# A change to a kernel

A Trainium2 kernel in Tile for eight cores. Each change is traced through the code before it is run; then its result is given, and at the end why.

## The inputs

From the reference program:

~~~python
kernel_name = 'mk_hybrid_d1_jaxref_r8_6d8276'
~~~

The reference program's inputs, by name, type and shape, before any split over the cores:

~~~text
L0_attn_a_x: bfloat16 [4, 1024, 256]
L0_attn_a_W_rvk: bfloat16 [768, 256]
L0_attn_a_W_out: bfloat16 [256, 256]
L0_attn_a_time_decay: bfloat16 [256]
L0_attn_a_time_first: bfloat16 [256]
L0_attn_b_wq: bfloat16 [256, 256]
L0_attn_b_bq: bfloat16 [256]
L0_attn_b_wk: bfloat16 [256, 256]
L0_attn_b_bk: bfloat16 [256]
L0_attn_b_wv: bfloat16 [256, 256]
L0_attn_b_bv: bfloat16 [256]
L0_attn_b_wg: bfloat16 [256, 256]
L0_attn_b_bg: bfloat16 [256]
L0_attn_b_wo: bfloat16 [256, 256]
L0_attn_b_bo: bfloat16 [256]
L0_attn_b_gn_w: bfloat16 [256]
L0_attn_b_gn_b: bfloat16 [256]
L0_attn_b_gamma: bfloat16 [16]
L0_ffn_router_w: bfloat16 [256, 64]
L0_ffn_router_bias: bfloat16 [64]
L0_ffn_wg: bfloat16 [64, 256, 64]
L0_ffn_wu: bfloat16 [64, 256, 64]
L0_ffn_wd: bfloat16 [64, 64, 256]
L0_ffn_swg: bfloat16 [2, 256, 256]
L0_ffn_swu: bfloat16 [2, 256, 256]
L0_ffn_swd: bfloat16 [2, 256, 256]
~~~

## The kernel

This version passes the check below.

~~~python
import contextlib
import heapq
import itertools
import numpy as np
import concourse.bass as bass
import concourse.tile as tile
from concourse import mybir
BF = mybir.dt.bfloat16
HF = mybir.dt.float16
F32 = mybir.dt.float32
ALU = mybir.AluOpType
ACTF = mybir.ActivationFunctionType
AX = mybir.AxisListType
NB = 4
E = 64
NBLK = 36
GRP = 4
NG = NBLK // GRP
EPS = 1e-5
BIG = -1.0e38
def input_shard_spec():
    return {"L0_attn_a_x": (None, ("core_a", "core_b", "hbm"), None)}
def _const_table():
    p = np.arange(128)
    t = np.arange(128)
    bm = (p[:, None] // 16 == t[None, :] // 16).astype(np.float32)
    hm = (p[:, None] // 16 == np.arange(8)[None, :]).astype(np.float32)
    m2 = ((p[:, None] % 32) // 16 == np.arange(2)[None, :]).astype(np.float32)
    rev = (127 - p)[:, None].astype(np.float32)
    up = (t + 1)[None, :].repeat(128, 0).astype(np.float32)
    dif = np.maximum(t[None, :] - p[:, None], 0).astype(np.float32)
    return np.concatenate([bm, hm, m2, rev, up, dif], axis=1)
def _rank_table():
    rt = np.zeros((8, 128, 16), np.float32)
    for r in range(8):
        for j in range(8):
            rt[r, :, j] = 128.0 * (r - 1 - j) if j < r else 0.0
            rt[r, :, 8 + j] = 0.0 if j < r else BIG
    return rt
SETS = {ACTF.Exp: "natural_log_exp_and_others", ACTF.Ln: "natural_log_exp_and_others", ACTF.Silu: "silu_and_others"}
DWELL = {SETS[ACTF.Exp]: 1.0, SETS[ACTF.Silu]: 3.0}
class _Clock:
    def __init__(self):
        self.now = self.fin = 0.0
        self.eng = {"PE": 0.0, "ACT": 0.0, "DVE": 0.0, "Pool": 0.0}
        self.w = {}
        self.table = None
        self.switched = self.dma = 0.0
        self.first = None
    @staticmethod
    def region(ap):
        dims = [list(d) for d in ap.ap]
        lo = ap.offset % dims[0][0] if dims[0][0] else 0
        return ap.tensor.name, lo, lo + sum((n - 1) * abs(st) for st, n in dims[1:]) + 1
    def ready(self, ap):
        name, lo, hi = self.region(ap)
        return max([t for a, b, t in self.w.get(name, ()) if a < hi and lo < b], default=0.0)
    def mark(self, ap, t):
        name, lo, hi = self.region(ap)
        old = [e for e in self.w.get(name, ()) if not (lo <= e[0] and e[1] <= hi)]
        self.w[name] = old + [(lo, hi, t)]
        self.fin = max(self.fin, t)
    def operands(self, args, kw):
        outs = [kw[k] for k in ("out", "accum_out") if kw.get(k) is not None]
        rest = list(args)
        if "out" not in kw:
            outs.insert(0, rest.pop(0))
        reads = [a for a in rest + [v for k, v in kw.items() if k not in ("out", "accum_out")] if hasattr(a, "tensor") and hasattr(a, "ap")]
        return outs, reads
    def cost(self, eng, op, args, kw):
        outs, reads = self.operands(args, kw)
        def size(a):
            return int(np.prod([d[1] for d in list(a.ap)[1:]] or [1]))
        n = max([size(outs[0])] + ([size(reads[0])] if "reduce" in op or op in ("max", "bn_stats") else []))
        two = all(mybir.dt.size(a.dtype) == 2 for a in outs[:1] + reads[:2])
        ps = any(a.tensor.name.startswith(("p", "acc")) for a in outs[:1] + reads[:2])
        if eng == "PE":
            c, hop = 0.066 * n / 128, 0.2
        elif eng == "ACT":
            vec = any(hasattr(kw.get(k), "tensor") for k in ("bias", "scale"))
            c, hop = (0.09 + 1.56e-3 * n if vec else 0.06 + 0.84e-3 * n), 0.2
            f = args[2] if op == "activation" else None
            if f in SETS and SETS[f] != self.table:
                c += 1.29
        elif eng == "DVE":
            if op == "reciprocal":
                c = 0.07 + 6.25e-3 * n
            elif op == "tensor_tensor_scan":
                c = 0.12 + 2e-3 * n
            else:
                vec = any(hasattr(kw.get(k), "tensor") for k in ("scalar", "scalar1", "scalar2"))
                flat = all(d[0] != 0 for a in reads for d in list(a.ap)[1:])
                fast = (two or op in ("tensor_scalar", "tensor_copy")) and (not ps or (two and op == "tensor_copy")) and flat and not vec
                c = 0.07 + n / (1920 if fast else 960) + (0.055 if vec else 0.0)
            hop = 0.14
        else:
            c = (0.16 if op == "tensor_scalar" else 0.1) + n * {"memset": 0.85e-3, "tensor_scalar": 1.6e-3, "affine_select": 0.95e-3}.get(op, 2.05e-3 if two else 2.4e-3)
            if kw.get("op") == ALU.pow:
                c += 0.4
            hop = 0.16
        return c, hop
    def issue(self, eng, op, args, kw):
        outs, reads = self.operands(args, kw)
        c, hop = self.cost(eng, op, args, kw)
        self.first = self.first or eng
        start = max([self.now, self.eng[eng]] + [self.ready(a) for a in reads])
        if op == "activation" and args[2] in SETS and SETS[args[2]] != self.table:
            self.table = SETS[args[2]]
            self.switched = start + 1.29
        self.eng[eng] = start + c
        for o in outs:
            self.mark(o, start + c + hop)
class _Eng:
    def __init__(self, eng, name, clk):
        self.eng, self.name, self.clk = eng, name, clk
    def __getattr__(self, op):
        real = getattr(self.eng, op)
        def run(*args, **kw):
            if op == "activation" and args[2] in SETS and SETS[args[2]] != self.clk.table:
                self.eng.preload_act_table_set(SETS[args[2]])
            r = real(*args, **kw)
            self.clk.issue(self.name, op, args, kw)
            return r
        return run
def kernel(tc, ins, outs):
    nc = tc.nc
    I = {k.replace("L0_", ""): v for k, v in ins.items()}
    out = outs[0]
    clk = _Clock()
    V, S, G, T = (_Eng(e, n, clk) for e, n in ((nc.vector, "DVE"), (nc.scalar, "ACT"), (nc.gpsimd, "Pool"), (nc.tensor, "PE")))
    id_d = nc.inline_tensor(np.eye(128, dtype=np.float16), name="cident")
    rmp_d = nc.inline_tensor((127 - np.arange(128))[None, :].repeat(128, 0).astype(np.float32), name="crmp")
    tab_d = nc.inline_tensor(_const_table(), name="ctab")
    rt_d = nc.inline_tensor(_rank_table(), name="crank")
    comb_d = [nc.dram_tensor(f"combd{i}", [2, 32, 128], HF, kind="Internal") for i in range(2 * NB)]
    with contextlib.ExitStack() as st:
        cst = st.enter_context(tc.tile_pool(name="cst", bufs=1))
        wrk = st.enter_context(tc.tile_pool(name="wrk", bufs=2))
        ps = st.enter_context(tc.tile_pool(name="ps", bufs=1, space=bass.MemoryType.PSUM))
        def ct(shape, dt, name):
            return cst.tile(shape, dt, name=name)
        def wt(shape, dt, name, bufs=None, tag=None):
            if bufs is None:
                bufs = 4 if int(np.prod(shape[1:])) <= 32 else 2
            return wrk.tile(shape, dt, tag=tag or name, name=name, bufs=bufs)
        def pbig():
            return ps.tile([128, 2, 256], F32, tag="ab", name="pab", bufs=3)
        def phalf(tag):
            return ps.tile([128, 2, 2, 128], HF, tag=tag, name="pt_" + tag, bufs=3)
        carx = [ct([128, 8, 2, 3], F32, f"carx{b}") for b in range(NB)]
        kvx = [ct([128, 8, 2, 16], F32, f"kvx{b}") for b in range(NB)]
        stx = [ct([128, 8, 2, 2], F32, f"stx{b}") for b in range(NB)]
        obuf = [ct([128, 8, 256], BF, f"obuf{b}") for b in range(NB)]
        pid_s = nc.sync.partition_id()
        xin = ct([128, NB, 256], BF, "xin")
        xsrc = I["attn_a_x"][:, :, :].rearrange("b p d -> p b d")
        nc.sync.dma_start(out=xin[:, 0:1, :], in_=xsrc[:, 0:1, :])
        ident = ct([128, 128], HF, "ident")
        nc.scalar.dma_start(out=ident[:], in_=id_d[:, :])
        arena = [ct([128, 1028], F32, f"arena{i}") for i in range(4)]
        wrvk = arena[2][:, 0:768].bitcast(BF).rearrange("p (a c) -> p a c", a=6)
        wsrc = I["attn_a_W_rvk"][:, :].rearrange("(a p) c -> p a c", p=128)
        nc.sync.dma_start(out=wrvk[:, 2:6, :], in_=wsrc[:, 2:6, :])
        nc.scalar.dma_start(out=wrvk[:, 0:2, :], in_=wsrc[:, 0:2, :])
        rt = ct([128, 16], F32, "rt")
        nc.sync.dma_start(out=rt[:], in_=rt_d[bass.ds(pid_s, 1)].rearrange("o p c -> (o p) c"))
        td = ct([128, 2], BF, "td")
        tf = ct([128, 2], BF, "tf")
        with nc.allow_non_contiguous_dma(reason="tiny"):
            nc.scalar.dma_start(out=td[:], in_=I["attn_a_time_decay"][:].rearrange("(g p) -> p g", p=128))
            nc.scalar.dma_start(out=tf[:], in_=I["attn_a_time_first"][:].rearrange("(g p) -> p g", p=128))
        rmp = ct([128, 128], F32, "rmp")
        nc.scalar.dma_start(out=rmp[:], in_=rmp_d[:, :])
        nc.sync.dma_start(out=xin[:, 1:, :], in_=xsrc[:, 1:, :])
        won = arena[1][:, 0:256].bitcast(BF).rearrange("p (a c) -> p a c", a=2)
        nc.scalar.dma_start(out=won, in_=I["attn_a_W_out"][:, :].rearrange("(a p) c -> p a c", p=128))
        rw = ct([128, 2, E], BF, "rw")
        nc.scalar.dma_start(out=rw[:], in_=I["ffn_router_w"][:, :].rearrange("(p k) e -> p k e", k=2))
        rb = ct([128, E], BF, "rb")
        nc.scalar.dma_start(out=rb[:], in_=I["ffn_router_bias"][:].partition_broadcast(128))
        gamb = ct([128, 16], BF, "gamb")
        nc.scalar.dma_start(out=gamb[:], in_=I["attn_b_gamma"][:].partition_broadcast(128))
        tab = ct([128, 395], F32, "tab")
        nc.sync.dma_start(out=tab[:], in_=tab_d[:, :])
        swg = ct([128, 2, 2, 256], BF, "swg")
        swu = ct([128, 2, 2, 256], BF, "swu")
        nc.sync.dma_start(out=swg[:], in_=I["ffn_swg"][:, :, :].rearrange("s (p k) h -> p s k h", k=2))
        nc.sync.dma_start(out=swu[:], in_=I["ffn_swu"][:, :, :].rearrange("s (p k) h -> p s k h", k=2))
        swd = ct([128, 4, 256], BF, "swd")
        nc.sync.dma_start(out=swd[:], in_=I["ffn_swd"][:, :, :].rearrange("s (a p) d -> p (s a) d", p=128))
        wg = [ct([128, 2, 8, 64], BF, f"wg{i}") for i in range(8)]
        wu = [ct([128, 2, 8, 64], BF, f"wu{i}") for i in range(8)]
        wd = [ct([128, 4, 256], BF, f"wd{i}") for i in range(8)]
        for i in range(8):
            for w, n in ((wg, "ffn_wg"), (wu, "ffn_wu")):
                for k in range(2):
                    nc.sync.dma_start(out=w[i][:, k, :, :],
                                      in_=I[n][8 * i:8 * i + 8].rearrange("e (p k) f -> k p e f", k=2)[k])
            nc.sync.dma_start(out=wd[i][:], in_=I["ffn_wd"][8 * i:8 * i + 8].rearrange("(b two) f d -> (two f) b d", two=2))
        bw = {}
        for n in ("wq", "wk", "wv", "wg"):
            bw[n] = ct([128, 2, 256], BF, "b" + n)
            nc.sync.dma_start(out=bw[n][:], in_=I["attn_b_" + n][:, :].rearrange("(p k) c -> p k c", k=2))
        bwo = ct([128, 2, 256], BF, "bwo")
        nc.sync.dma_start(out=bwo[:], in_=I["attn_b_wo"][:, :].rearrange("(g p) c -> p g c", p=128))
        pv = {}
        for n in ("bq", "bk", "bg", "gn_w", "gn_b"):
            pv[n] = ct([128, 2], BF, "pv" + n)
            with nc.allow_non_contiguous_dma(reason="tiny"):
                nc.sync.dma_start(out=pv[n][:], in_=I["attn_b_" + n][:].rearrange("(g p) -> p g", p=128))
        rowb = ct([1, 3, 256], BF, "rowb")
        for i, n in enumerate(("bk", "bv", "bo")):
            nc.sync.dma_start(out=rowb[:, i, :], in_=I["attn_b_" + n][:].unsqueeze(0))
        def vg(name, **kw):
            clk.first = clk.first or "any"
            t = [max(clk.now, clk.eng[e]) + sum(clk.cost(e, name, (), kw)) for e in ("DVE", "Pool")]
            getattr(V if t[0] <= t[1] else G, name)(**kw)
        def table(f):
            while clk.table not in (None, SETS[f]) and clk.now < clk.switched + DWELL[clk.table] - 1e-6:
                yield ("at", clk.switched + DWELL[clk.table])
        nhalf = ct([128, 2], F32, "nhalf")
        G.memset(nhalf[:], -0.5)
        ones1 = ct([1, 128], BF, "ones1")
        G.memset(ones1[:], 1.0)
        identb = ct([128, 128], BF, "identb")
        wdec = ct([128, 2], F32, "wdec")
        wr = ct([128, 2, 128], F32, "wr")
        wD = ct([128, 2, 8], F32, "wD")
        wT = ct([128, 2, 768], BF, "wT")
        vexp = [ct([128, 16, 128], HF, f"vexp{i}") for i in range(2)]
        def setup_a():
            V.tensor_copy(identb[:], ident[:])
            yield 0.0
            for i, a in enumerate((4, 5, 2, 3, 0, 1)):
                pt = ps.tile([128, 2, 128], BF, tag=("pg", "pu")[i % 2], name="ptw", bufs=2)
                for k in range(2):
                    T.transpose(pt[:, k, :], wrvk[:, a, k::2], identb[:])
                (V.tensor_copy if i % 2 else S.copy)(wT[:, :, a * 128:(a + 1) * 128], pt[:])
        def setup_w():
            S.activation(wdec[:], td[:], ACTF.Exp)
            yield 0.0
            V.tensor_scalar(out=wdec[:], in0=wdec[:], scalar1=-1.0, scalar2=None, op0=ALU.mult)
            yield 0.0
            for g in range(2):
                V.tensor_scalar(out=wr[:, g, :], in0=rmp[:], scalar1=wdec[:, g:g + 1], scalar2=None, op0=ALU.mult)
            yield 0.0
            for g in range(2):
                V.scalar_tensor_tensor(out=wD[:, g, :], in0=rt[:, 0:8], scalar=wdec[:, g:g + 1], in1=rt[:, 8:16],
                                       op0=ALU.mult, op1=ALU.add)
        woT = ct([128, 2, 256], BF, "woT")
        def setup_wo():
            for s in range(2):
                pt = ps.tile([128, 2, 128], BF, tag=("pg", "pu")[s], name="ptw", bufs=2)
                for a in range(2):
                    T.transpose(pt[:, a, :], won[:, a, s * 128:(s + 1) * 128], identb[:])
                S.copy(woT[:, s, :], pt[:].rearrange("p a d -> p (a d)"))
        xr = [ct([128, 256], F32, f"xr{b}") for b in range(NB)]
        def layernorm_T(xt, tagp, split, res, ev=None):
            nh = 2 if split else 1
            yield ("acq", "ln")
            nbuf = {"f": 3, "a": 4, "b": 2}[tagp]
            o = [wt([128, 2, 128], HF, tagp + ("xnT", "xlT")[i], nbuf) for i in range(nh)]
            st6 = wt([128, 6], F32, "st6", 4)
            mv = wt([128, 2], F32, "mv", 4)
            rs = wt([128, 1], F32, "rs", 4)
            nb = wt([128, 1], F32, "nb", 4)
            V.bn_stats(out=st6[:], in_=xt)
            V.bn_aggr(out=mv[:], in_=st6[:])
            yield 0.6
            G.tensor_scalar(out=rs[:], in0=mv[:, 1:2], scalar1=EPS, scalar2=None, op0=ALU.add)
            G.tensor_tensor(out=rs[:], in0=rs[:], in1=nhalf[:, 0:1], op=ALU.pow)
            yield 0.9
            V.scalar_tensor_tensor(out=nb[:], in0=mv[:, 0:1], scalar=-1.0, in1=rs[:], op0=ALU.mult, op1=ALU.mult)
            yield 0.2
            xh = wt([128, 256], HF, "lnxh", 4)
            S.activation(xh[:], xt, ACTF.Identity, scale=rs[:, 0:1], bias=nb[:, 0:1])
            if split:
                xn = wt([128, 256], F32, "lnxn", 3)
                vg("tensor_scalar", out=xn[:], in0=xt, scalar1=rs[:, 0:1], scalar2=nb[:, 0:1], op0=ALU.mult, op1=ALU.add)
            yield 0.7
            tag = "ab"
            yield ("acq", tag)
            pt = phalf(tag)
            for k in range(2):
                T.transpose(pt[:, 0, k, :], xh[:, k::2], ident[:])
            if split:
                xl = wt([128, 256], HF, "lnxl", 4)
                vg("tensor_tensor", out=xl[:], in0=xn[:], in1=xh[:], op=ALU.subtract)
            yield 0.6
            V.tensor_copy(o[0][:], pt[:, 0])
            res.append(o)
            if split:
                yield 0.4
                if ev:
                    yield ("set", ev)
                for k in range(2):
                    T.transpose(pt[:, 1, k, :], xl[:, k::2], ident[:])
                yield 0.5
                S.copy(o[1][:], pt[:, 1])
            yield ("rel", tag)
            yield ("rel", "ln")
            yield 0.5
        shared = [t[:] for t in carx + kvx + stx + obuf]
        with tc.collective(replica_groups=[list(range(8))], shared_outs=shared, sems=4 * NB) as cc:
            def gather(i, dst, src):
                t = max(clk.now, clk.ready(src), clk.eng["Pool"])
                clk.eng["Pool"] = t + 0.15
                clk.mark(dst, t + 4.5)
                cc.remote_dma_broadcast_einops(dst, src, remote_sem=cc.sems[i], repeat="R p f -> S p R f")
                cc.wait_inc(cc.sems[i], 16, acquire=[dst])
            clk.mark(wrvk, 3.0)
            clk.mark(rmp[:], 3.0)
            for i, w in enumerate((swg, swu)):
                clk.mark(w[:], 9.0 + 3.0 * i)
            for i in range(8):
                clk.mark(wg[i][:], 14.0 + 3.9 * i)
                clk.mark(wu[i][:], 15.5 + 3.9 * i)
                clk.mark(wd[i][:], 16.5 + 3.9 * i)
            def fl(t):
                return t.rearrange("p a b c -> p a (b c)")
            def stage_a(b):
                r_ = []
                yield from layernorm_T(xin[:, b, :], "a", True, r_)
                xnT = r_[0]
                if b < 3:
                    yield ("wait", ("wT", "wo", "wT")[b])
                else:
                    yield ("wait", ("A", 0))
                a0 = arena[b % 3]
                a1 = vexp[2 - b][:].rearrange("p h n -> p (h n)").bitcast(F32) if b in (1, 2) else arena[3]
                kv = a0[:, 0:512].rearrange("p (s g t) -> p s g t", s=2, g=2)
                ex = a1[:, 0:768].rearrange("p (s g t) -> p s g t", s=3, g=2)
                o = p = a0[:, 512:770].rearrange("p (g t) -> p g t", g=2)
                q = a0[:, 770:1028].rearrange("p (g t) -> p g t", g=2)
                er = wt([128, 2, 128], F32, "er", 3)
                def project(i):
                    yield ("acq", "ab")
                    pk = pbig()
                    for (dst, d0) in (((pk[:, 0, 0:128], 512), (pk[:, 0, 128:256], 640), (pk[:, 1, 0:128], 256),
                                       (pk[:, 1, 128:256], 384)), ((pk[:, 0, 0:128], 0), (pk[:, 0, 128:256], 128)))[i]:
                        for m in range(2):
                            for k in range(2):
                                T.matmul(dst, wT[:, k, d0:d0 + 128], xnT[m][:, k, :], start=(k == 0 and m == 0),
                                         stop=(k == 1 and m == 1))
                    yield 1.0
                    if i == 0:
                        S.copy(kv, pk[:].rearrange("p s (g t) -> p s g t", g=2))
                    else:
                        S.copy(er[:].rearrange("p g t -> p (g t)"), pk[:, 0, :])
                    yield ("rel", "ab")
                    if i == 1:
                        yield 0.0
                        yield from table(ACTF.Exp)
                        S.activation(er[:], er[:], ACTF.Exp)
                        yield 0.0
                        V.tensor_scalar(out=er[:], in0=er[:], scalar1=float(np.exp(17.0)), scalar2=None, op0=ALU.min)
                        yield 0.0
                        yield ("set", ("er", b))
                yield from project(0)
                ks, vs = kv[:, 0], kv[:, 1]
                te = wt([128, 2, 128], F32, "te", 3)
                vg("tensor_tensor", out=te[:], in0=ks, in1=wr[:], op=ALU.add)
                car = wt([128, 2, 3], F32, "car")
                nm = wt([128, 2], F32, "nm")
                V.tensor_reduce(out=nm[:], in_=te[:], axis=AX.X, op=ALU.max, negate=True)
                yield 0.9
                V.tensor_scalar(out=car[:, :, 0], in0=nm[:], scalar1=-1.0, scalar2=None, op0=ALU.mult)
                yield from table(ACTF.Exp)
                for g in range(2):
                    S.activation(te[:, g, :], te[:, g, :], ACTF.Exp, bias=nm[:, g:g + 1], accum_out=car[:, g, 2:3])
                yield 0.8
                junk = wt([128, 128], F32, "junk")
                for g in range(2):
                    V.scalar_tensor_tensor(out=junk[:], in0=te[:, g, :], scalar=1.0, in1=vs[:, g, :], op0=ALU.mult,
                                           op1=ALU.mult, accum_out=car[:, g, 1:2])
                yield 0.5
                yield ("spawn", project(1), clk.now)
                gather(b, carx[b][:].rearrange("p r g s -> p r (g s)"), car[:].rearrange("p g s -> p (g s)"))
                yield 4.0
                cx = carx[b][:]
                tt = wt([128, 2, 8], F32, "cmb_t")
                V.tensor_tensor(out=tt[:], in0=cx[:, :, :, 0].rearrange("p r g -> p g r"), in1=wD[:], op=ALU.add)
                ini = wt([128, 2, 3], F32, "ini")
                om = wt([128, 2], F32, "cmb_o")
                V.tensor_reduce(out=om[:], in_=tt[:], axis=AX.X, op=ALU.max)
                V.tensor_scalar(out=om[:], in0=om[:], scalar1=-1.0e30, scalar2=None, op0=ALU.max)
                V.tensor_tensor(out=tt[:], in0=tt[:], in1=om[:].unsqueeze(2).to_broadcast([128, 2, 8]), op=ALU.subtract)
                yield 0.6
                yield from table(ACTF.Exp)
                S.activation(tt[:], tt[:], ACTF.Exp)
                for g in range(2):
                    V.tensor_tensor_scan(out=o[:, g, 1:], data0=wdec[:, g:g + 1].to_broadcast([128, 128]), data1=ks[:, g, :],
                                         initial=om[:, g:g + 1], op0=ALU.add, op1=ALU.max)
                G.tensor_copy(o[:, :, 0], om[:])
                yield 0.8
                pq = wt([128, 2, 2, 8], F32, "cmb_pq")
                V.tensor_tensor(out=pq[:], in0=cx[:, :, :, 1:3].rearrange("p r g s -> p g s r"),
                                in1=tt[:].unsqueeze(2).to_broadcast([128, 2, 2, 8]), op=ALU.mult)
                V.tensor_reduce(out=ini[:, :, 0:2], in_=pq[:], axis=AX.X, op=ALU.add)
                vg("tensor_tensor", out=ex[:, 1], in0=ks, in1=o[:, :, 1:], op=ALU.subtract)
                vg("tensor_tensor", out=ex[:, 0], in0=o[:, :, 0:128], in1=o[:, :, 1:], op=ALU.subtract)
                for g in range(2):
                    V.scalar_tensor_tensor(out=ex[:, 2, g, :], in0=ks[:, g, :], scalar=tf[:, g:g + 1], in1=o[:, g, 0:128],
                                           op0=ALU.add, op1=ALU.subtract)
                V.tensor_scalar(out=ex[:, 2], in0=ex[:, 2], scalar1=24.0, scalar2=None, op0=ALU.min)
                yield 1.0
                yield from table(ACTF.Exp)
                S.activation(ex[:, 1], ex[:, 1], ACTF.Exp)
                yield 0.5
                G.tensor_copy(q[:, :, 0], ini[:, :, 1])
                for g in range(2):
                    S.activation(ex[:, 0, g], ex[:, 0, g], ACTF.Exp, bias=wdec[:, g:g + 1])
                S.activation(ex[:, 2], ex[:, 2], ACTF.Exp)
                a2, b2, ed = ex[:, 0], ex[:, 1], ex[:, 2]
                bv = te
                vg("tensor_tensor", out=bv[:], in0=b2, in1=vs, op=ALU.mult)
                G.tensor_copy(p[:, :, 0], ini[:, :, 0])
                yield 0.7
                for g in range(2):
                    V.tensor_tensor_scan(out=q[:, g, 1:], data0=a2[:, g, :], data1=b2[:, g, :], initial=ini[:, g, 1:2],
                                         op0=ALU.mult, op1=ALU.add)
                yield 0.8
                for g in range(2):
                    V.tensor_tensor_scan(out=p[:, g, 1:], data0=a2[:, g, :], data1=bv[:, g, :], initial=ini[:, g, 0:1],
                                         op0=ALU.mult, op1=ALU.add)
                den = b2
                num = ed
                vg("tensor_tensor", out=den, in0=q[:, :, 0:128], in1=ed, op=ALU.add)
                vg("tensor_tensor", out=num, in0=ed, in1=vs, op=ALU.mult)
                yield ("wait", ("er", b))
                clk.fin = max(clk.now, clk.ready(den))
                yield 0.0
                V.scalar_tensor_tensor(out=den, in0=er[:], scalar=1.0, in1=den, op0=ALU.add, op1=ALU.mult)
                yield 0.0
                yield from table(ACTF.Ln)
                S.activation(den, den, ACTF.Ln)
                S.activation(den, den, ACTF.Exp, scale=-1.0)
                tden = clk.fin
                clk.fin = max(clk.now, clk.ready(p), clk.ready(num))
                yield 0.0
                vg("tensor_tensor", out=num, in0=num, in1=p[:, :, 0:128], op=ALU.add)
                yield 0.0
                vg("tensor_tensor", out=num, in0=num, in1=er[:], op=ALU.mult)
                yield ("at", tden)
                V.tensor_tensor(out=num, in0=num, in1=den, op=ALU.mult)
                yield 0.0
                y = wt([128, 2, 2, 128], HF, "y")
                S.copy(y[:, 0], num)
                yield 0.5
                vg("tensor_tensor", out=y[:, 1], in0=num, in1=y[:, 0], op=ALU.subtract)
                yield 0.8
                yield ("acq", "ab")
                pp = pbig()
                for m in range(2):
                    for g in range(2):
                        T.matmul(pp[:, 0, :], y[:, m, g, :], woT[:, g, :], start=(g == 0 and m == 0), stop=(g == 1 and m == 1))
                yield 0.7
                V.tensor_tensor(out=xr[b][:], in0=pp[:, 0, :], in1=xin[:, b, :], op=ALU.add)
                yield ("rel", "ab")
                yield ("set", ("A", b))
                yield 0.0
            routed = {}
            def ffn_route(b, which):
                r_ = []
                yield ("acq", "f")
                routed[which, b] = [r_, None]
                yield from layernorm_T(xr[b][:], "f", True, r_, ("xn", which, b))
                xnT = r_[0]
                yield ("acq", "ab")
                pl = ps.tile([128, 256], F32, tag="ab", name="pmisc", bufs=3)
                for m in range(2):
                    for k in range(2):
                        T.matmul(pl[:, 0:E], xnT[m][:, k, :], rw[:, k, :], start=(k == 0 and m == 0), stop=(k == 1 and m == 1))
                yield 0.4
                mx = wt([128, 1], F32, "mx")
                V.tensor_reduce(out=mx[:], in_=pl[:, 0:E], axis=AX.X, op=ALU.max, negate=True)
                lb = wt([128, E], F32, "lb")
                V.tensor_tensor(out=lb[:], in0=pl[:, 0:E], in1=rb[:], op=ALU.add)
                t8 = wt([128, 8], F32, "t8")
                V.max(out=t8[:], in_=lb[:])
                yield 0.4
                ex = wt([128, E], F32, "rex")
                S.copy(ex[:], pl[:, 0:E])
                yield ("rel", "ab")
                yield 0.0
                yield from table(ACTF.Exp)
                S.activation(ex[:], ex[:], ACTF.Exp, bias=mx[:, 0:1])
                if which == 0 and b == 0:
                    yield ("set", "ex")
                yield 0.7
                sm = wt([128, 1], F32, "rsm")
                V.scalar_tensor_tensor(out=ex[:], in0=lb[:], scalar=t8[:, 3:4], in1=ex[:], op0=ALU.is_ge, op1=ALU.mult,
                                       accum_out=sm[:])
                V.reciprocal(sm[:], sm[:])
                cb = wt([128, E], HF, "cb")
                V.tensor_scalar(out=cb[:].rearrange("p (two b) -> p b two", two=2),
                                in0=ex[:].rearrange("p (b two) -> p b two", two=2), scalar1=sm[:, 0:1], scalar2=None, op0=ALU.mult)
                yield 0.8
                yield ("acq", "ab")
                pt = ps.tile([128, 2, 128], HF, tag="ab", name="ptc", bufs=3)
                T.transpose(pt[0:64, 0, :], cb[:], ident[:])
                yield 0.3
                cT = wt([64, 128], HF, "cT")
                V.tensor_copy(cT[:], pt[0:64, 0, :])
                yield ("rel", "ab")
                yield 0.3
                cd = comb_d[which * NB + b]
                dq = nc.sync
                dq.dma_start(out=cd[:, :, :].rearrange("two b t -> (two b) t"), in_=cT[:])
                cBs = []
                clk.dma = max(clk.ready(cT[:]) + 3.4, clk.dma)
                for hf in range(2):
                    cB = wt([128, 16, 128], HF, f"cB{hf}", 3)
                    for i in range(2):
                        dq.dma_start(out=cB[64 * i:64 * i + 64, :, :],
                                     in_=cd[i, 16 * hf:16 * hf + 16].unsqueeze(0).to_broadcast([64, 16, 128]))
                    clk.dma += 1.6
                    clk.mark(cB[:], clk.dma + 2.0)
                    cBs.append((cB, clk.dma + 2.0))
                for hf in range(2):
                    yield ("at", cBs[hf][1])
                    routed[which, b][1] = [c for c, _ in cBs]
                    yield ("set", ("cb", which, b, hf))
            def ffn_all():
                order = [(w, b) for w in range(2) for b in range(NB)]
                groups = [(f, gi) for f in order for gi in range(NG)]
                hid, dead, accs, slots = {}, {}, {}, {"pg": [0.0, 0.0], "pu": [0.0, 0.0]}
                NH = 8
                def group(f, gi, pg, pu, h):
                    if f == (0, 0):
                        yield ("wait", "ex")
                    yield from table(ACTF.Silu)
                    sg = wt([128, GRP, 128], HF, "sg", 3)
                    S.activation(sg[:], pg[:], ACTF.Silu)
                    slots["pg"].append(clk.eng["ACT"] + 0.1)
                    clk.fin = max(clk.fin, clk.ready(pu[:]))
                    yield 0.0
                    V.tensor_tensor(out=h[:], in0=pu[:], in1=sg[:], op=ALU.mult)
                    slots["pu"].append(clk.eng["DVE"] + 0.1)
                    yield 0.0
                    if gi > 0:
                        hf = (gi - 1) // 4
                        yield ("wait", ("cb",) + f + (hf,))
                        cB = routed[f][1][hf]
                        tv, tg = (max(clk.now, clk.eng[e]) for e in ("DVE", "Pool"))
                        eng = G if tg + 1.1 <= tv + 0.335 + 1.5 else V
                        eng.tensor_tensor(out=h[:], in0=h[:], in1=cB[:, 4 * (gi - 1) - 16 * hf:4 * gi - 16 * hf, :], op=ALU.mult)
                        yield 0.0
                    yield ("delay", 0.6)
                    hid[f, gi] = h
                ng = nd = 0
                while nd < len(groups):
                    if nd < len(groups) and groups[nd] in hid and (ng - nd >= 2 or ng == len(groups) or groups[ng][0] != groups[nd][0]):
                        f, gi = groups[nd]
                        h = hid.pop((f, gi))
                        if gi == 0:
                            accs[f] = ps.tile([128, 256], F32, tag="acc", name="acc")
                        for j in range(GRP):
                            rhs = swd[:, j, :] if gi == 0 else wd[gi - 1][:, j, :]
                            T.matmul(accs[f][:], h[:, j, :], rhs, start=(gi == 0 and j == 0), stop=(gi == NG - 1 and j == GRP - 1))
                        nd += 1
                        if gi == NG - 1:
                            (fin1 if f[0] == 0 else fin2)(f[1], accs.pop(f))
                            yield ("later", [("set", ("x",) + f), ("rel", "f")])
                        yield ("at", clk.eng["PE"])
                        continue
                    if (ng < len(groups) and ng - nd < NH and ("xn",) + groups[ng][0] in done
                            and len(slots["pg"]) > ng and len(slots["pu"]) > ng
                            and slots["pg"][ng] <= clk.now + 0.05 and slots["pu"][ng] <= clk.now + 0.45):
                        f, gi = groups[ng]
                        ws = (swg, swu) if gi == 0 else (wg[gi - 1], wu[gi - 1])
                        if max(clk.ready(w[:]) for w in ws) <= clk.now:
                            xnT = routed[f][0][0][0]
                            ng += 1
                            pg = ps.tile([128, GRP, 128], F32, tag="pg", name="pg", bufs=2)
                            pu = ps.tile([128, GRP, 128], F32, tag="pu", name="pu", bufs=2)
                            h = wt([128, GRP, 128], HF, "hid", NH)
                            for dst, w in ((pg, ws[0]), (pu, ws[1])):
                                for j in range(GRP):
                                    for k in range(2):
                                        if gi == 0:
                                            lhsT = w[:, j // 2, k, (j % 2) * 128:(j % 2) * 128 + 128]
                                        else:
                                            lhsT = w[:, k, 2 * j:2 * j + 2, :].rearrange("p e f -> p (e f)")
                                        T.matmul(dst[:, j, :], lhsT, xnT[:, k, :], start=(k == 0), stop=(k == 1))
                                if dst is pg:
                                    tpg = clk.eng["PE"] + 0.2
                                    yield ("at", clk.eng["PE"])
                            yield ("spawn", group(f, gi, pg, pu, h), tpg)
                            yield ("at", clk.eng["PE"])
                            continue
                    yield ("at", clk.now + 0.1)
            bc = {}
            def setup_b():
                hm = tab[:, 128:136]
                lgb = ct([128, 16], F32, "lgb")
                S.activation(lgb[:], gamb[:], ACTF.Ln)
                yield 1.0
                lgm = ct([128, 2, 8], F32, "lgm")
                V.tensor_tensor(out=lgm[:], in0=lgb[:].rearrange("p (g h) -> p g h", g=2),
                                in1=hm.unsqueeze(1).to_broadcast([128, 2, 8]), op=ALU.mult)
                lgc = ct([128, 2], F32, "lgc")
                V.tensor_reduce(out=lgc[:], in_=lgm[:], axis=AX.X, op=ALU.add)
                gpw = ct([128, 16], F32, "gpw")
                V.tensor_scalar(out=gpw[:], in0=lgb[:], scalar1=tab[:, 138:139], scalar2=None, op0=ALU.mult)
                yield 1.0
                S.activation(gpw[:], gpw[:], ACTF.Exp)
                kvw = ct([128, 8, 2], F32, "kvw")
                for g in range(2):
                    V.scalar_tensor_tensor(out=kvw[:, :, g], in0=rt[:, 0:8], scalar=lgc[:, g:g + 1], in1=rt[:, 8:16],
                                           op0=ALU.mult, op1=ALU.add)
                yield 0.5
                S.activation(kvw[:], kvw[:], ACTF.Exp)
                gup = ct([128, 2, 128], HF, "gup")
                for g in range(2):
                    S.activation(gup[:, g, :], tab[:, 139:267], ACTF.Exp, scale=lgc[:, g:g + 1])
                dm = ct([128, 16, 128], HF, "dm")
                for h in range(16):
                    yield from table(ACTF.Exp)
                    S.activation(dm[:, h, :], tab[:, 267:395], ACTF.Exp, scale=lgb[:, h:h + 1])
                    yield 0.0
                yield 1.0
                G.affine_select(out=dm[:], in_=dm[:], pattern=[[0, 16], [1, 128]], compare_op=ALU.is_ge,
                                fill=0.0, base=0, channel_multiplier=-1)
                onesb = ct([128, 128], F32, "onesb")
                V.tensor_scalar(out=onesb[:], in0=tab[:, 0:128], scalar1=1.0 / 128.0, scalar2=None, op0=ALU.mult)
                m2 = ct([128, 2], HF, "m2")
                V.tensor_copy(m2[:], tab[:, 136:138])
                for i in (1, 0):
                    yield ("wait", ("A", 2 - i))
                    G.memset(vexp[i][:], 0.0)
                    yield 0.0
                yield ("set", "B")
                bc.update(gpw=gpw, kvw=kvw, gup=gup, dm=dm, onesb=onesb, m2=m2, vexp=vexp)
            def stage_b(b):
                bm = tab[:, 0:128]
                dm = bc["dm"]
                vexp = bc["vexp"][b % 2]
                r_ = []
                yield from layernorm_T(xr[b][:], "b", False, r_)
                xnT = r_[0]
                sT = arena[1 + b % 2][:, 0:1024].bitcast(HF).rearrange("p (h n) -> p h n", h=16)
                so = wt([128, 2, 8, 16], HF, "so")
                qs = wt([128, 2, 128], HF, "qs")
                gate = wt([128, 2, 128], HF, "gate")
                def kvpart():
                    yield ("acq", "ab")
                    pt_ = pbig()
                    for i, n in enumerate(("wk", "wv")):
                        for k in range(2):
                            T.matmul(pt_[:, i, :], xnT[0][:, k, :], bw[n][:, k, :], start=(k == 0), stop=False)
                        T.matmul(pt_[:, i, :], ones1[:], rowb[:, i, :], start=False, stop=True)
                    yield 0.0
                    ks = wt([128, 16, 16], HF, "ks")
                    V.tensor_tensor(out=ks[:], in0=pt_[:, 0, :].rearrange("p (h i) -> p h i", h=16),
                                    in1=bc["gpw"][:].unsqueeze(2).to_broadcast([128, 16, 16]), op=ALU.mult)
                    vt = wt([128, 256], HF, "vt")
                    S.copy(vt[:], pt_[:, 1, :])
                    yield ("rel", "ab")
                    yield 0.0
                    yield ("acq", "ab")
                    pkv = pbig()
                    for g in range(2):
                        T.matmul(pkv[:, 0, g * 128:(g + 1) * 128],
                                 ks[:].rearrange("p h i -> p (h i)")[:, g * 128:(g + 1) * 128],
                                 vt[:, g * 128:(g + 1) * 128], start=True, stop=True)
                    for g in range(2):
                        full = vexp[:, g * 8:(g + 1) * 8, :]
                        diag = bass.AP(full.tensor, full.offset, [list(full.ap[0]), [144, 8], [1, 16]])
                        G.tensor_copy(diag, vt[:, g * 128:(g + 1) * 128].rearrange("p (h i) -> p h i", h=8))
                    clk.fin = max(clk.now, clk.ready(pkv[:, 0, :]))
                    yield 0.0
                    km = wt([128, 2, 128], F32, "km", 3)
                    V.tensor_tensor(out=km[:], in0=pkv[:, 0, :].rearrange("p (g c) -> p g c", g=2),
                                    in1=bm.unsqueeze(1).to_broadcast([128, 2, 128]), op=ALU.mult)
                    kc = wt([128, 2, 16], F32, "kc")
                    V.tensor_reduce(out=kc[:], in_=km[:].rearrange("p g (h v) -> p g v h", h=8), axis=AX.X, op=ALU.add)
                    yield ("rel", "ab")
                    yield 0.0
                    gather(NB + b, fl(kvx[b][:]), kc[:].rearrange("p g v -> p (g v)"))
                    yield 0.0
                    cm = wt([128, 2, 16, 8], F32, "km", 3)
                    vg("tensor_tensor", out=cm[:], in0=kvx[b][:].rearrange("p r g v -> p g v r"),
                                    in1=bc["kvw"][:].rearrange("p r g -> p g r").unsqueeze(2).to_broadcast([128, 2, 16, 8]),
                                    op=ALU.mult)
                    sc = wt([128, 2, 16], F32, "sc")
                    yield 0.0
                    V.tensor_reduce(out=sc[:], in_=cm[:], axis=AX.X, op=ALU.add)
                    yield 0.0
                    vg("tensor_tensor", out=so[:], in0=sc[:].unsqueeze(2).to_broadcast([128, 2, 8, 16]),
                                    in1=bm.rearrange("p (h v) -> p h v", h=8).unsqueeze(1).to_broadcast([128, 2, 8, 16]), op=ALU.mult)
                    yield 0.0
                    yield ("set", ("so", b))
                def scores(j, qe, kT):
                    sT4 = sT.rearrange("p (g h) n -> p g h n", g=2)
                    dm4 = dm[:].rearrange("p (g h) n -> p g h n", g=2)
                    yield ("acq", "ab")
                    psc = pbig()
                    for g in range(2):
                        T.matmul(psc[:, g, :], kT[32 * j:32 * j + 32, g, :], qe[32 * j:32 * j + 32, g, :, :],
                                 start=True, stop=True)
                    yield 0.0
                    V.tensor_tensor(out=sT4[:, :, 2 * j:2 * j + 2, :], in0=psc[:].rearrange("p g (c n) -> p g c n", c=2),
                                    in1=dm4[:, :, 2 * j:2 * j + 2, :], op=ALU.mult)
                    yield ("rel", "ab")
                    yield 0.0
                    yield ("set", ("sT", b, j))
                def qkpart():
                    yield ("acq", "ab")
                    pq = pbig()
                    for i, n in enumerate(("wq", "wk")):
                        for g in range(2):
                            for k in range(2):
                                T.matmul(pq[:, i, g * 128:(g + 1) * 128], bw[n][:, k, g * 128:(g + 1) * 128], xnT[0][:, k, :],
                                         start=(k == 0), stop=(k == 1))
                    yield 0.0
                    qT = wt([128, 2, 128], HF, "qT")
                    kT = wt([128, 2, 128], HF, "kT")
                    for g in range(2):
                        for dst, i, n in ((qT, 0, "bq"), (kT, 1, "bk")):
                            S.activation(dst[:, g, :], pq[:, i, g * 128:(g + 1) * 128], ACTF.Identity, bias=pv[n][:, g:g + 1])
                    yield ("rel", "ab")
                    yield 0.0
                    qe = wt([128, 2, 2, 128], HF, "qe")
                    vg("tensor_tensor", out=qe[:], in0=qT[:].unsqueeze(2).to_broadcast([128, 2, 2, 128]),
                                    in1=bc["m2"][:].unsqueeze(1).unsqueeze(3).to_broadcast([128, 2, 2, 128]), op=ALU.mult)
                    tq = clk.fin
                    vg("tensor_tensor", out=qs[:], in0=qT[:], in1=bc["gup"][:], op=ALU.mult)
                    for j in range(4):
                        yield ("spawn", scores(j, qe, kT), tq)
                def gatepart():
                    yield ("acq", "ab")
                    pgt = pbig()
                    for g in range(2):
                        for k in range(2):
                            T.matmul(pgt[:, 0, g * 128:(g + 1) * 128], bw["wg"][:, k, g * 128:(g + 1) * 128], xnT[0][:, k, :],
                                     start=(k == 0), stop=(k == 1))
                    yield 0.0
                    yield from table(ACTF.Silu)
                    for g in range(2):
                        S.activation(gate[:, g, :], pgt[:, 0, g * 128:(g + 1) * 128], ACTF.Silu, bias=pv["bg"][:, g:g + 1])
                    yield ("rel", "ab")
                    yield ("set", ("gate", b))
                yield ("spawn", kvpart(), clk.now)
                yield ("spawn", qkpart(), clk.now)
                for j in range(4):
                    yield ("wait", ("sT", b, j))
                yield ("spawn", gatepart(), clk.now)
                yield ("wait", ("so", b))
                yield ("acq", "ab")
                pret = pbig()
                for g in range(2):
                    for h in range(8):
                        T.matmul(pret[:, 0, g * 128:(g + 1) * 128], vexp[:, g * 8 + h, :], sT[:, g * 8 + h, :], start=(h == 0), stop=False)
                    T.matmul(pret[:, 0, g * 128:(g + 1) * 128], so[:, g, :, :].rearrange("p h v -> p (h v)"), qs[:, g, :],
                             start=False, stop=True)
                yield 1.2
                retS = wt([128, 2, 128], F32, "retS")
                S.copy(retS[:], pret[:, 0, :].rearrange("p (g c) -> p g c", g=2))
                yield ("rel", "ab")
                yield 0.5
                bst = wt([128, 2, 6], F32, "bst")
                mv = wt([128, 2, 2], F32, "bmv")
                for g in range(2):
                    V.bn_stats(out=bst[:, g, :], in_=retS[:, g, :])
                    V.bn_aggr(out=mv[:, g, :], in_=bst[:, g, :])
                for g in range(2):
                    V.scalar_tensor_tensor(out=mv[:, g, 1:2], in0=mv[:, g, 0:1], scalar=mv[:, g, 0:1], in1=mv[:, g, 1:2],
                                           op0=ALU.mult, op1=ALU.add)
                yield 1.2
                gather(2 * NB + b, fl(stx[b][:]), mv[:].rearrange("p g s -> p (g s)"))
                yield 4.5
                ssum = wt([128, 4], F32, "ssum")
                V.tensor_reduce(out=ssum[:], in_=stx[b][:].rearrange("p r g s -> p s g r"), axis=AX.X, op=ALU.add)
                yield 0.3
                yield ("acq", "ab")
                pst = pbig()
                T.matmul(pst[:, 0, 0:4], bc["onesb"][:], ssum[:], start=True, stop=True)
                yield 0.4
                ms = wt([128, 4], F32, "ms")
                V.tensor_copy(ms[:], pst[:, 0, 0:4])
                yield ("rel", "ab")
                va = wt([128, 2], F32, "va")
                V.tensor_tensor(out=va[:], in0=ms[:, 0:2], in1=ms[:, 0:2], op=ALU.mult)
                V.tensor_tensor(out=va[:], in0=ms[:, 2:4], in1=va[:], op=ALU.subtract)
                yield 0.4
                G.tensor_scalar(out=va[:], in0=va[:], scalar1=0.0, scalar2=EPS, op0=ALU.max, op1=ALU.add)
                G.tensor_tensor(out=va[:], in0=va[:], in1=nhalf[:], op=ALU.pow)
                yield 1.0
                yield ("wait", ("gate", b))
                ga = wt([128, 2], F32, "ga")
                gb = wt([128, 2], F32, "gb")
                V.tensor_tensor(out=ga[:], in0=va[:], in1=pv["gn_w"][:], op=ALU.mult)
                V.tensor_tensor(out=gb[:], in0=ms[:, 0:2], in1=ga[:], op=ALU.mult)
                V.tensor_tensor(out=gb[:], in0=pv["gn_b"][:], in1=gb[:], op=ALU.subtract)
                gr = wt([128, 2, 128], HF, "gr")
                for g in range(2):
                    S.activation(gr[:, g, :], retS[:, g, :], ACTF.Identity, scale=ga[:, g:g + 1], bias=gb[:, g:g + 1])
                yield 0.0
                V.tensor_tensor(out=gr[:], in0=gr[:], in1=gate[:], op=ALU.mult)
                yield 1.0
                yield ("acq", "ab")
                po = pbig()
                for g in range(2):
                    T.matmul(po[:, 0, :], gr[:, g, :], bwo[:, g, :], start=(g == 0), stop=False)
                T.matmul(po[:, 0, :], ones1[:], rowb[:, 2, :], start=False, stop=True)
                yield 0.6
                V.tensor_tensor(out=xr[b][:], in0=po[:, 0, :], in1=xr[b][:], op=ALU.add)
                yield ("rel", "ab")
                yield 0.4
            def fin1(b, acc):
                V.tensor_tensor(out=xr[b][:], in0=acc[:], in1=xr[b][:], op=ALU.add)
            def fin2(b, acc):
                fo = wt([128, 256], BF, "fo")
                V.tensor_tensor(out=fo[:], in0=acc[:], in1=xr[b][:], op=ALU.add)
                gather(3 * NB + b, obuf[b][:], fo[:])
                nc.sync.dma_start(out=out[b, :, :].rearrange("(r p) d -> p r d", p=128), in_=obuf[b][:])
            OFFS = (0.0, 2.0, 5.0, 8.0)
            done = {}
            def batch(b, start):
                yield ("delay", start)
                yield from stage_a(b)
                yield from ffn_route(b, 0)
                yield ("wait", ("x", 0, b))
                yield ("prio", 4 + b)
                yield 0.5
                yield ("wait", ("B", b - 2) if b >= 2 else "B")
                yield ("wait", ("A", 1 + b % 2))
                yield from stage_b(b)
                yield ("set", ("B", b))
                yield from ffn_route(b, 1)
            def setup():
                yield 0.1
                yield from setup_a()
                yield ("set", "wT")
                yield ("delay", 2.0)
                setup_wo()
                yield ("set", "wo")
                yield ("prio", 50)
                yield ("delay", 8.0)
                yield from setup_b()
            heap, waiting, n, prio, first = [], {}, itertools.count(), {}, {}
            def push(t, g):
                heapq.heappush(heap, (t, prio[g], next(n), g))
            def place(g):
                while g.gi_yieldfrom is not None:
                    g = g.gi_yieldfrom
                return g.gi_code, g.gi_frame.f_lineno
            ffn = ffn_all()
            for g, p in [(setup(), -2), (setup_w(), 0.5)] + [(batch(b, OFFS[b]), b) for b in range(NB)] + [(ffn, 100)]:
                prio[g] = p
                push(0.0, g)
            with tc.manual_schedule(engines={mybir.EngineType.PE, mybir.EngineType.Activation, mybir.EngineType.DVE,
                                             mybir.EngineType.Pool}):
                free = {k: [0.0] * c for k, c in (("ab", 3), ("f", 3), ("ln", 3))}
                def fire(ev, t):
                    op, arg = ev
                    if op == "set":
                        done[arg] = t
                        for w in waiting.pop(arg, ()):
                            push(t, w)
                    elif waiting.get(arg):
                        k = min(range(len(waiting[arg])), key=lambda i: prio[waiting[arg][i]])
                        push(t, waiting[arg].pop(k))
                    else:
                        free[arg].append(t)
                def later(evs):
                    for ev in evs:
                        yield ev
                while heap:
                    t, _, _, g = heapq.heappop(heap)
                    at = place(g)
                    eng = None if g is ffn else first.get(at)
                    if eng:
                        busy = min(clk.eng["DVE"], clk.eng["Pool"]) if eng == "any" else clk.eng[eng]
                        if busy > t + 0.02:
                            push(busy, g)
                            continue
                    clk.now = clk.fin = t
                    clk.first = None
                    while True:
                        v = next(g, None)
                        if v is None:
                            break
                        if not isinstance(v, tuple):
                            push(clk.fin, g)
                            break
                        op, arg = v[0], v[1]
                        if op == "at":
                            push(max(t, arg), g)
                            break
                        if op == "delay":
                            push(t + arg, g)
                            break
                        if op == "prio":
                            prio[g] = arg
                        elif op == "spawn":
                            prio[arg] = prio[g] if g is not ffn else -1
                            push(v[2], arg)
                        elif op == "later":
                            h = later(arg)
                            prio[h] = -5
                            push(clk.fin, h)
                        elif op == "wait":
                            if arg not in done:
                                waiting.setdefault(arg, []).append(g)
                                break
                        elif op == "acq":
                            if not free[arg]:
                                waiting.setdefault(arg, []).append(g)
                                break
                            ft = min(free[arg])
                            free[arg].remove(ft)
                            if ft > t:
                                push(ft, g)
                                break
                        else:
                            fire(v, max(t, clk.fin) if op == "rel" else t)
                    first[at] = clk.first
                assert not any(waiting.values()), waiting
~~~

## The check

Each version is built for the chip and then run in the instruction-level simulator with its race detector on. The run must end, and the outputs must be finite and agree with the reference within bounds. A version can fail by a data race, a semaphore race, a deadlock, NaN or inf, wrong values, a read of memory that it has not written, or a refusal by the build. The simulator fills memory that was never written with NaN and refuses most reads of bytes that still belong to an earlier tile. Tile gives a tile its slot at its first write; tiles of one tag take their slots in the order in which the code first writes them, while other ready work may be reordered; a deadlock over slots is found when the kernel is built. The race detector takes semaphore waits and drains, with what follows from them, as order. Queue order serves between TensorE's matmuls and transposes, except in the row-tile case below; on another engine it does not order a compute instruction's write after an earlier compute instruction's read, whatever the distance. It also counts as data races, when nothing orders them, two engines on one PSUM bank and 32-partition quadrant, reads included; two matmuls from different row tiles of one tiling mode into one bank and quadrant; and two Pool instructions in which different Q7 cores both read or both write the same 16 partitions, the cores being counted from each operand's start partition. A wait on an engine's compute instruction covers its earlier compute instructions. Most reads of SBUF or PSUM bytes last written under another tensor's name are refused, padding included.

## Change 1, to the kernel above

~~~diff
--- before.py
+++ after.py
@@ -325,9 +325,9 @@
                 if b < 3:
                     yield ("wait", ("wT", "wo", "wT")[b])
                 else:
-                    yield ("wait", ("A", 0))
-                a0 = arena[b % 3]
-                a1 = vexp[2 - b][:].rearrange("p h n -> p (h n)").bitcast(F32) if b in (1, 2) else arena[3]
+                    yield ("acq", "f")
+                a0 = arena[b] if b < 3 else wt([128, 1028], F32, "a30", 3, "cB0")
+                a1 = wt([128, 1024], F32, "a31", 3, "cB1") if b == 3 else vexp[2 - b][:].rearrange("p h n -> p (h n)").bitcast(F32) if b in (1, 2) else arena[3]
                 kv = a0[:, 0:512].rearrange("p (s g t) -> p s g t", s=2, g=2)
                 ex = a1[:, 0:768].rearrange("p (s g t) -> p s g t", s=3, g=2)
                 o = p = a0[:, 512:770].rearrange("p (g t) -> p g t", g=2)
@@ -458,6 +458,8 @@
                 V.tensor_tensor(out=xr[b][:], in0=pp[:, 0, :], in1=xin[:, b, :], op=ALU.add)
                 yield ("rel", "ab")
                 yield ("set", ("A", b))
+                if b == 3:
+                    yield ("rel", "f")
                 yield 0.0
             routed = {}
             def ffn_route(b, which):
@@ -507,6 +509,8 @@
                 cd = comb_d[which * NB + b]
                 dq = nc.sync
                 dq.dma_start(out=cd[:, :, :].rearrange("two b t -> (two b) t"), in_=cT[:])
+                if which == 0 and b > 1:
+                    yield ("wait", ("A", 3))
                 cBs = []
                 clk.dma = max(clk.ready(cT[:]) + 3.4, clk.dma)
                 for hf in range(2):
~~~

### Trace

1. Hunks in order.
 - Hunk 1: batch 3 of `stage_a` drops `("wait", ("A", 0))` for `("acq", "f")`. Its `a0` becomes `a30`, [128,1028] F32 under tag `cB0`, and its `a1` becomes `a31`, [128,1024] F32 under tag `cB1`, both with bufs=3. Batches 0 to 2 keep `arena[b]`.
 - Hunk 2: batch 3 releases one `f` token after setting `("A", 3)`.
 - Hunk 3: `ffn_route(b, 0)` for b = 2, 3 waits for `("A", 3)` before its `cB` tiles.

2. Shapes. `cB` is 16·128·2 = 4096 bytes, `a31` is 4096 and `a30` is 4112. Only the `cB0` slots grow, by 16 bytes before padding. The views `a0[:, 770:1028]` and `a1[:, 0:768]` stay inside. The growth is small, so no total is formed.

3. Are bytes of `a30` or `a31` read before a write? `S.copy(kv, ...)` fills 0:512. The o scan fills columns 1 to 128 of each g and `G.tensor_copy(o[:, :, 0], om[:])` fills column 0; q is filled likewise before `q[:, :, 0:128]`. `ex[:, 1]`, `ex[:, 0]` and `ex[:, 2]` are each written before their Exp. That closes.

4. Does batch 3 reach `wT`, `wr` or `woT` too early without its old wait? `OFFS[3]` is 8.0. `setup_a` emits its transposes near 0.4 and sets `wT`; `setup_wo` follows about 2.0 later; `setup_w` ends within the first few microseconds. All these writes precede batch 3 in the trace, and Tile adds the waits.

5. Can the `f` tokens starve? There are three. Batch 3 asks near 12, when no route has one, so it gets a token at once. Batches 0 and 1 take the other two. Batch 2 waits for `A3` or for the end of FFN (0,0). If it gets a token first, hunk 3 parks it, while batch 3 already holds its own and continues. Batch 3 then requests again for its route, and FFN (0,0) returns a token without needing batch 3. No cycle is seen in the generators or in the `cB` count.

6. What else did the old wait limit? With `("wait", ("A", 0))`, at most three batches were past the projection of `stage_a`. Two long-lived tiles have exactly three slots: `te = wt([128, 2, 128], F32, "te", 3)` and `er = wt([128, 2, 128], F32, "er", 3)`. Neither line is in the diff. The axnT/axlT tiles have 4, and the small `car`, `ini`, `om` and `pq` have at most 32 elements, hence 4.

7. How long does `te` live? It is written at `vg(... out=te[:], in0=ks, in1=wr[:])`, then reused as `bv = te`, and last read by the p scan, `data1=bv[:, g, :]`. `er` lives until `in1=er[:]` in the num product, later still.

8. Clock for batch 0. Layernorm ends near 4.3: stats 0.7, Pool ops 1.9, Identity 2.9, transposes and copies the rest. Projection and kv copy end near 6.3, `te` is written near 6.5, exps and junk end near 8.6. `gather` marks its target 4.5 later, about 13.1. The max chain, two o scans, `pq` and the `ex` subtractions bring it to about 16.5, the exps to about 17.3, the q scans to about 18, so the p scan is emitted near 18.5.

9. Clock for batch 3. Start 8.0, layernorm to about 12.3, no wait for `f`, projection and copy to about 14.3, so `te` is written near 14.5, perhaps 1 or 2 later under contention. Batches 1 and 2 start at 2.0 and 5.0 and write `te` near 8.5 and 11. So te0, te1 and te2 hold all three slots when te3 is written, and none has had its last read.

10. Does the queue order then close a cycle? `tc.manual_schedule` lists PE, Activation, DVE and Pool, so their instructions keep the emitted order. The te3 write waits for te0's release, which needs batch 0's p scan on DVE. If te3 goes to DVE, that scan sits behind it. If `vg` picks Pool, batch 0's `G.tensor_copy(p[:, :, 0], ini[:, :, 0])` sits behind it on Pool, and the den/num work needs it too; before that come `G.tensor_copy(o[:, :, 0], om[:])` or `q[:, :, 0]`, which the scans' consumers read. The te0 slot is thus never freed. Since `tc.manual_schedule` keeps the emitted order on these engines, nothing overtakes.

11. `er` repeats the pattern: er3's `S.copy` comes near 17, and er0's last read follows batch 0's scans near 20, with batch 0 Activation work possibly behind er3's copy.

12. Remaining: `arena[0]` and `arena[3]` now serve only batch 0; `sT` uses arena 1 and 2 after `A1` and `A2`. That is clean.

13. Weighing: the fourth `te` writer precedes the first one's last read by about 4 microseconds of modelled time. Only heavy contention on batch 3 would reverse that. The forecast is a slot deadlock found when the kernel is built; memory contents look sound otherwise.

Verdict before the run: it deadlocks (chance of passing: 17 in 100).

### Result

The version deadlocked.

~~~text
concourse.bass_interp.DeadlockException: Deadlock detected!
Tile te_564 (needed by I-565, InstTensorTensor from kernel.py::121) is waiting for a slot of tag 'te' (without tag= or offset=, a tile's tag is its name) of pool 'wrk' (bufs=3); all of that tag's slots are held by te_393, te_440, te_521.
If the tiles on a line above must be live at the same time, raise bufs= for their tag or give some of them another tag.
Core 0, ins I-568, InstTensorReduce from kernel.py::121 deadlocked waiting for instruction I-565, InstTensorTensor from kernel.py::121 to complete in instruction I-568
Core 0, ins I-570, InstTensorScalarPtr from kernel.py::121 deadlocked waiting for instruction I-568, InstTensorReduce from kernel.py::121 to start in instruction I-570
Core 0, ins I-583, InstTensorTensor from kernels/ti
~~~

## Trying a fix

Steps 9 and 10 found it: te_564 is batch 3's fourth `te`; te_393, te_440 and te_521 hold bufs=3. Step 11 gives `er` the same fault. Each needs four places. Four slots for both risk the nearly full SBUF, so `te` moves into `a1`'s unused columns 768 to 1023.

~~~diff
--- before.py
+++ after.py
@@ -333,5 +333,5 @@
                 o = p = a0[:, 512:770].rearrange("p (g t) -> p g t", g=2)
                 q = a0[:, 770:1028].rearrange("p (g t) -> p g t", g=2)
-                er = wt([128, 2, 128], F32, "er", 3)
+                er = wt([128, 2, 128], F32, "er", 4)
                 def project(i):
                     yield ("acq", "ab")
@@ -359,9 +359,9 @@
                 yield from project(0)
                 ks, vs = kv[:, 0], kv[:, 1]
-                te = wt([128, 2, 128], F32, "te", 3)
-                vg("tensor_tensor", out=te[:], in0=ks, in1=wr[:], op=ALU.add)
+                te = a1[:, 768:1024].rearrange("p (g t) -> p g t", g=2)
+                vg("tensor_tensor", out=te, in0=ks, in1=wr[:], op=ALU.add)
                 car = wt([128, 2, 3], F32, "car")
                 nm = wt([128, 2], F32, "nm")
-                V.tensor_reduce(out=nm[:], in_=te[:], axis=AX.X, op=ALU.max, negate=True)
+                V.tensor_reduce(out=nm[:], in_=te, axis=AX.X, op=ALU.max, negate=True)
                 yield 0.9
                 V.tensor_scalar(out=car[:, :, 0], in0=nm[:], scalar1=-1.0, scalar2=None, op0=ALU.mult)
@@ -414,5 +414,5 @@
                 a2, b2, ed = ex[:, 0], ex[:, 1], ex[:, 2]
                 bv = te
-                vg("tensor_tensor", out=bv[:], in0=b2, in1=vs, op=ALU.mult)
+                vg("tensor_tensor", out=bv, in0=b2, in1=vs, op=ALU.mult)
                 G.tensor_copy(p[:, :, 0], ini[:, :, 0])
                 yield 0.7
~~~

Each batch has its own `a1` of at least 1024 floats, and `ex` ends at column 768, so no `te` waits for a slot; four `er` slots serve four batches. Space falls by 3072 bytes and rises by 1024. `a31` is now first written earlier, still well before any route's `cB`. The memsets of `vexp` follow the last reads. The remaining risk is `y`, with two slots and four closely spaced batches, or a stall over `cB` that the first fault hid. Chance of passing: 77 in 100.

The patched version passed the check.

The run confirms that the kernel with change 1 and the patch builds and passes in the simulator; it was not run on a chip. The patch cures the fault and keeps change 1. The `er` slot was not tested alone, so step 11's fault stays unproven. "no `te` waits for a slot" is too strong: batch 3's `te` makes the first write of `a31`, which takes a `cB1` slot. Four `te` slots would be another way, if SBUF has room for them beside the fourth `er` slot; that was not run.

## Why change 1 failed

A tile takes its slot at its first write, and when all slots of its tag are held it must wait for a holder's last use; the check and the message rest on this rule. Before the change, `("wait", ("A", 0))` protected both three-slot tags: that event is set after batch 0's final residual add, past its last `te` and `er` reads, so at most three batches held them.

On a chip. The build stops while the instructions are being ordered, so no program exists and nothing reaches a chip.

The trace in hindsight. Steps 6 to 10 decided it: three slots, three holders, a fourth writer emitted before the first last read. Step 10 is wrong in one reason of its Pool branch: "`G.tensor_copy(p[:, :, 0], ini[:, :, 0])` sits behind it on Pool" does not hold te0, since the p scan reads `a2`, `bv` and `ini`, not `p` column 0. Nor does the copy into `q[:, :, 0]`, which the den add reads. The copy into `o[:, :, 0]` would hold te0 if it were emitted after the te3 write, because `ex[:, 0]`, which becomes `a2`, reads that column. The message's I-568, an InstTensorReduce that waits for the blocked add, is likely the reduce that reads `te`, which the step omits; behind it on DVE the scans cannot start. The message does not give the engine of I-565. The clock times of steps 8 and 9 are estimates, not run, though the three holders agree with them. The `er` doubt of step 11 was not run separately; the patched version gives `er` four slots for its four batches.

To carry over. When a change removes a wait that limits how many generators run at once, count the `bufs` of every tag whose tile lives across yields, including lines the diff does not touch, and place the extra first write and its readers against the oldest tile's last use in each engine's emitted order.
